# A change to a kernel

A Trainium2 kernel in raw Bass. Each change is traced through the code before it is run; then its result is given, and at the end why.

## The inputs

From the reference program:

~~~python
kernel_name = 'mk_gps_d2_gnn_r8_18c931'
~~~

The reference program's inputs, by name, type and shape:

~~~text
x: float32 [6250, 256]
src: int32 [100000]
dst: int32 [100000]
edge_weight: float32 [100000]
L0_gnn_W_l: float32 [256, 256]
L0_gnn_b_l: float32 [256]
L0_gnn_W_r: float32 [256, 256]
L0_gnn_b_r: float32 [256]
L0_gnn_att: float32 [8, 32]
L0_gnn_bias: float32 [256]
L0_mix_Wq: float32 [256, 256]
L0_mix_bq: float32 [256]
L0_mix_Wk: float32 [256, 256]
L0_mix_bk: float32 [256]
L0_mix_Wv: float32 [256, 256]
L0_mix_bv: float32 [256]
L0_mix_Wfc: float32 [256, 256]
L0_mix_bfc: float32 [256]
L0_ffn_Wg: float32 [256, 8]
L0_ffn_bg: float32 [8]
L0_ffn_W1: float32 [8, 256, 512]
L0_ffn_b1: float32 [8, 512]
L0_ffn_W2: float32 [8, 512, 256]
L0_ffn_b2: float32 [8, 256]
L1_gnn_W1: float32 [256, 64]
L1_gnn_b1: float32 [64]
L1_gnn_W2: float32 [64, 256]
L1_gnn_b2: float32 [256]
L1_mix_w_qkv: float32 [256, 768]
L1_mix_b_qkv: float32 [768]
L1_mix_kln_g: float32 [32]
L1_mix_kln_b: float32 [32]
L1_mix_vln_g: float32 [32]
L1_mix_vln_b: float32 [32]
L1_mix_w1: float32 [256, 256]
L1_mix_b1: float32 [256]
L1_mix_w2: float32 [256, 256]
L1_mix_b2: float32 [256]
L1_ffn_gate_w: float32 [256, 8]
L1_ffn_gate_b: float32 [8]
L1_ffn_w1: float32 [8, 256, 1024]
L1_ffn_b1: float32 [8, 1024]
L1_ffn_w2: float32 [8, 1024, 256]
L1_ffn_b2: float32 [8, 256]
~~~

## The kernel

This version passes the check below. Parts that the changes do not touch are left out, as marked.

~~~python
from contextlib import ExitStack
import numpy as np
import concourse.bass as bass
from concourse import mybir
ALU = mybir.AluOpType
ACT = mybir.ActivationFunctionType
AX = mybir.AxisListType
F32 = mybir.dt.float32
BF16 = mybir.dt.bfloat16
I32 = mybir.dt.int32
U32 = mybir.dt.uint32
U8 = mybir.dt.uint8
P = 128
N = 6250
D = 256
# ... lines 16 to 44 left out
NE = 8
# ... lines 46 to 49 left out
F1 = 1024
CAP = -(-5 * N // (4 * NE))
CT = (CAP + P - 1) // P
# ... lines 53 to 83 left out
    last = min(n for _, _, n in stages) // unroll
# ... lines 85 to 95 left out
def at_least(k, n):
    return not isinstance(k, int) or k >= n
# ... lines 98 to 106 left out
def edge_steps(nc, m, a):
    with ExitStack() as ctx:
        def sb(name, shape, dt=F32):
            return ctx.enter_context(nc.sbuf_tensor("es_" + name, shape, dt))
        def ps(name):
            return ctx.enter_context(nc.psum_tensor("es_" + name, [P, 512], F32))
# ... lines 113 to 162 left out
        with nc.Block(no_gpsimd_drain=True) as block:
            @block.sync
            def _(sp):
                tiles = a["dst"][0:(NT - 1) * P].rearrange("(t e) -> e t", e=P)
                sp.dma_start(ends[:, 0, 0:NT - 1], tiles[0:1, :], allow_slow_non_contiguous=True).then_inc(endsin, 16)
                sp.dma_start(ends[:, 1, 0:NT - 1], tiles[P - 1:P, :], allow_slow_non_contiguous=True).then_inc(endsin, 16)
# ... lines 169 to 181 left out
                sp.dma_start(m.btab_d.rearrange("(j p) -> p j", p=P), bint[:, :], allow_slow_non_contiguous=True).then_inc(stored, 16)
                sp.wait_ge(planned, 3)
                sp.dma_start(m.ptab_d.rearrange("(j p) -> p j", p=P), pint[:, :], allow_slow_non_contiguous=True).then_inc(stored, 16)
                sp.wait_ge(planned, 4)
                sp.dma_start(m.stab_d.rearrange("(j p) -> p j", p=P), sint[:, :], allow_slow_non_contiguous=True).then_inc(stored, 16)
                sp.wait_ge(planned, 5)
                sp.dma_start(m.need_d.rearrange("(j p) -> p j", p=P), nint[:, :], allow_slow_non_contiguous=True).then_inc(stored, 16)
# ... lines 189 to 387 left out
def projection_weights(nc, m, ctx):
    def sb(name, shape):
        return ctx.enter_context(nc.sbuf_tensor("pn_" + name, shape, F32))
    m.flb = ctx.enter_context(nc.sbuf_tensor("es_flb", [P, SJ, P], BF16))
    m.projections = (sb("wl", [P, KC, LW]), sb("wr", [P, KC, LW]), sb("wlt", [P, KC, D]), sb("wrt", [P, KC, D]),
                     sb("bl", [P, LW]), sb("br", [P, LW]), sb("bcol", [P, 2, KC]), sb("attc", [P, KC]))
def load_projections(act, m, a):
# ... lines 395 to 398 left out
    for out, w in ((bl[:, 0:D], "L0_gnn_b_l"), (br[:, 0:D], "L0_gnn_b_r")):
        act.dma_start(out, a[w].partition_broadcast(P)).then_inc(m.weighted, 16)
    for out, w in ((bcol[:, 0, :], "L0_gnn_b_l"), (bcol[:, 1, :], "L0_gnn_b_r")):
        act.dma_start(out, a[w].rearrange("(c p) -> p c", p=P), allow_slow_non_contiguous=True).then_inc(m.weighted, 16)
    act.dma_start(attc[:, :], a["L0_gnn_att"].rearrange("h c -> (h c)").rearrange("(c p) -> p c", p=P), allow_slow_non_contiguous=True).then_inc(m.weighted, 16)
def project_nodes(nc, m, a):
    with ExitStack() as ctx:
        def sb(name, shape, dt=F32):
            return ctx.enter_context(nc.sbuf_tensor("pn_" + name, shape, dt))
# ... lines 408 to 419 left out
        bank = [ctx.enter_context(nc.psum_tensor(f"pn_bank{i}", [P, 512], F32)) for i in range(8)]
# ... lines 421 to 427 left out
        with nc.Block() as block:
            @block.sync
            def _(sp):
# ... lines 431 to 435 left out
                sp.dma_start(m.need, ends_of_groups, allow_slow_non_contiguous=True).then_inc(m.stored, 16)
# ... lines 437 to 565 left out
def score_edges(nc, m, a):
    with ExitStack() as ctx:
        def sb(name, shape, dt=F32):
            return ctx.enter_context(nc.sbuf_tensor("se_" + name, shape, dt))
        def ps(name, shape, dt=F32):
            return ctx.enter_context(nc.psum_tensor("se_" + name, shape, dt))
# ... lines 572 to 589 left out
        with nc.Block() as block:
# ... lines 591 to 605 left out
            def _(sp):
                def load_locals(h, u, r):
# ... lines 608 to 612 left out
                    sp.dma_start(dlb[:, u // 2, :], m.dlr_d[bass.ds(g * GS, GS), :].rearrange("k e -> (k e)").partition_broadcast(P))\
# ... lines 614 to 689 left out
            def _(act):
                act.dma_start(attb[:, :], a["L0_gnn_att"].rearrange("h c -> (h c)").partition_broadcast(P)).then_inc(s["att_in"], 16)
# ... lines 692 to 702 left out
                for g in range(CH + late):
                    spread(g, g % 2, g // 2)
                    if g >= late:
                        c = g - late
                        act.dma_start(key[c * H:(c + 1) * H, :], kd[c].partition_broadcast(H)).then_inc(s["keys"], 16)
# ... lines 708 to 728 left out
def normalise_edges(nc, m, a):
    with ExitStack() as ctx:
        def sb(name, shape, dt=F32):
            return ctx.enter_context(nc.sbuf_tensor("ne_" + name, shape, dt))
        cols, carry, fix = sb("cols", [P, 4]), sb("carry", [P, 2]), sb("fix", [P, 4])
        rows = sb("rows", [1, 6, 2, P])
        bank = [ctx.enter_context(nc.psum_tensor(f"ne_bank{i}", [P, 512], F32)) for i in range(4)]
# ... lines 736 to 741 left out
        fold = [ctx.enter_context(nc.psum_tensor(f"ne_fold{i}", [P, 512], F32)) for i in range(4)]
# ... lines 743 to 749 left out
        with nc.Block() as block:
# ... lines 751 to 776 left out
            def _(sp):
# ... lines 778 to 781 left out
                sp.dma_start(bq[:, :], a["L0_mix_bq"].rearrange("(c p) -> p c", p=P), allow_slow_non_contiguous=True).then_inc(s["weights"], 16)
                sp.dma_start(m.fbias[:, :], a["L0_gnn_bias"].partition_broadcast(P)).then_inc(s["weights"], 16)
                sp.dma_start(bfc[:, :], a["L0_mix_bfc"].partition_broadcast(P)).then_inc(s["weights"], 16)
# ... lines 785 to 949 left out
def aggregate_edges(nc, m, a):
    with ExitStack() as ctx:
        def sb(name, shape, dt=F32):
            return ctx.enter_context(nc.sbuf_tensor("ae_" + name, shape, dt))
# ... lines 954 to 957 left out
        sums = ctx.enter_context(nc.psum_tensor("ae_sums", [P, BANKS, 512], F32))
# ... lines 959 to 1042 left out
def expert_weights0(nc, m, ctx):
    FC = F0 // P
    m.w1_0 = m.big0[:, 0:KC * NE * F0].rearrange("p (c n) -> p c n", c=KC)
    m.b1_0 = m.big0[:, KC * NE * F0:KC * NE * F0 + NE * FC]
    n = NS * H // (NE * D)
    rest = ctx.enter_context(nc.sbuf_tensor("w2_0", [P, FC - n, NE * D], F32))
    m.w2_0 = [m.ex[:, c * NE * D:(c + 1) * NE * D] for c in range(n)] + [rest[:, c, :] for c in range(FC - n)]
    m.b2_0 = ctx.enter_context(nc.sbuf_tensor("b2_0", [P, NE, D], F32))
# ... lines 1051 to 1055 left out
def attend_and_route0(nc, m, a):
    with ExitStack() as ctx:
        def sb(name, shape, dt=F32):
            return ctx.enter_context(nc.sbuf_tensor("ar_" + name, shape, dt))
# ... lines 1060 to 1078 left out
        bank = [ctx.enter_context(nc.psum_tensor(f"ar_bank{i}", [P, 512], F32)) for i in range(8)]
        s = {n: m.sem("ar_" + n) for n in ("weights masks sqrt chain mixed res_ready stat var std "
                                           "xn_ready xt_made xt_ready g_made g_back counted totals t_ready f_ready slots sent0 sent1 sent2 "
                                           "experts biases ended blanked").split()}
# ... lines 1083 to 1092 left out
        with nc.Block(no_gpsimd_drain=True) as block:
            @block.sync
            def _(sp):
                for k in range(NB):
# ... lines 1097 to 1101 left out
                    if k == 2:
                        sp.dma_start(wg[:, :, :], a["L0_ffn_Wg"].rearrange("(c p) n -> p c n", p=P)).then_inc(s["weights"], 16)
                        sp.dma_start(bg[:, :], a["L0_ffn_bg"].partition_broadcast(P)).then_inc(s["weights"], 16)
                sp.wait_ge(s["mixed"], NB)
                for e in range(NE):
                    sp.dma_start(m.b2_0[:, e, :], a["L0_ffn_b2"][e].partition_broadcast(P)).then_inc(s["biases"], 16)
# ... lines 1108 to 1116 left out
                sp.wait_ge(s["biases"], 16 * NE)
# ... lines 1118 to 1225 left out
                    V.tensor_tensor(both[:, :, :], mask1[:, :, :], mask2[:, :, :], ALU.add).then_inc(s["counted"], 1)
# ... lines 1227 to 1318 left out
            def _(act):
# ... lines 1320 to 1337 left out
                act.dma_start(m.b1_0, a["L0_ffn_b1"].rearrange("e (f p) -> p (e f)", p=P), allow_slow_non_contiguous=True)\
# ... lines 1339 to 1391 left out
def experts0(nc, m, a):
    with ExitStack() as ctx:
        def sb(name, shape, dt=F32):
            return ctx.enter_context(nc.sbuf_tensor("e0_" + name, shape, dt))
        FC = F0 // P
        w1, b1, w2, b2 = m.w1_0, m.b1_0, m.w2_0, m.b2_0
# ... lines 1398 to 1400 left out
        ht, y = sb("ht", [P, 2, FC, UN]), sb("y", [P, 2, 2, D])
        bank = [ctx.enter_context(nc.psum_tensor(f"e0_bank{i}", [P, 512], F32)) for i in range(8)]
# ... lines 1403 to 1408 left out
        with nc.Block(no_gpsimd_drain=True) as block:
# ... lines 1410 to 1421 left out
            def _(dve):
# ... lines 1423 to 1438 left out
                def bias2(j, u, r):
# ... lines 1440 to 1445 left out
                    V.tensor_tensor(y[:, u, :, :], y_ps[u][:, :].rearrange("p (t d) -> p t d", t=2),
                                    b2[:, bass.ds(e, 1), :].to_broadcast([P, 2, D]), ALU.add).then_inc(s["y_ready"], 1)
# ... lines 1448 to 1460 left out
            def _(act):
# ... lines 1462 to 1466 left out
                def gelu(j, u, r):
# ... lines 1468 to 1470 left out
                    for f in range(FC):
                        if f % 2 == 0:
                            act.wait_ge(s["h_made"], 2 * j + f // 2 + 1)
                        nc.scalar.activation(ht[:, u, f, :], hidden(u, f), ACT.Gelu, bias=b1[:, bass.ds(e * FC + f, 1)])\
# ... lines 1475 to 1477 left out
            def _(pe):
# ... lines 1479 to 1487 left out
                def up(j, u, r):
                    pe.wait_ge(s["w_ready"], j + 1)
                    pe.wait_ge(s["xt_ready"], j + 1)
                    if at_least(j, 2):
                        pe.wait_ge(s["ht_ready"], FC * (j - 1))
                    for f in range(FC):
# ... lines 1494 to 1499 left out
                def down(j, u, r):
# ... lines 1501 to 1503 left out
                    pe.wait_ge(s["ht_ready"], FC * (j + 1))
                    if at_least(j, 2):
                        pe.wait_ge(s["y_ready"], j - 1)
                    for t in range(2):
                        for c in range(FC):
                            last = nc.tensor.matmul(y_ps[u][:, t * D:(t + 1) * D], ht[:, u, c, t * P:(t + 1) * P], w2[c][:, bass.ds(e * D, D)],
                                                    start=(c == 0), stop=(c == FC - 1))
                    last.then_inc(s["y_made"], 1)
                pipeline(pe, T0, 2, (0, turn), (1, up), (2, down))
def combine_and_project(nc, m, a):
    with ExitStack() as ctx:
        def sb(name, shape, dt=F32):
            return ctx.enter_context(nc.sbuf_tensor("cp_" + name, shape, dt))
# ... lines 1517 to 1521 left out
        bank = [ctx.enter_context(nc.psum_tensor(f"cp_bank{i}", [P, 512], F32)) for i in range(6)]
# ... lines 1523 to 1630 left out
def convolve(nc, m, a, which):
    with ExitStack() as ctx:
        def sb(name, shape, dt=F32):
            return ctx.enter_context(nc.sbuf_tensor(f"v{which}_" + name, shape, dt))
        NR = NG // 2
        rows = m.big0[:, 2 * NB * MH:2 * NB * MH + RING * MH].rearrange("p (r n) -> p r n", n=MH)
        oh = sb("oh", [P, 2, GS, P])
        xt = sb("xt", [P, D])
        bank = [ctx.enter_context(nc.psum_tensor(f"v{which}_bank{i}", [P, 512], F32)) for i in range(8)]
        s = {n: m.sem(f"v{which}_" + n) for n in "in0 in1 tiles_in oh_ready summed added started xt_in weights".split()}
        landed = [s["in0"], s["in1"]]
        iota = bank[3 + which][:, 0:P]
        table = m.t_d.rearrange("b p n -> (b p) n")
        if which == 0:
            wkv, bkv = sb("wkv", [P, KC, 2, H, HC]), sb("bkv", [P, 2, H, HC])
            wmean, bmean = sb("wmean", [P, KC, 2, H]), sb("bmean", [P, 2, H])
            kvb, sq = sb("kvb", [P, 2, H, HC]), sb("sq", [P, 2, H, HC])
            var, std, rstd = sb("var", [P, 2, H]), sb("std", [P, 2, H]), sb("rstd", [P, 2, H])
            kn, vn = sb("kn", [P, KC, P + 1]), sb("vn", [P, D])
            b1row = sb("b1row", [P, MH])
            s.update({n: m.sem("v0_" + n) for n in ("chain centred kv_made kvb_ready squared summed16 var_ready std_ready rstd_ready "
                                                    "kn_ready kv_used scaled biased table stored sums_out").split()})
            mixed = s["kv_made"]
        else:
            w2, b2 = sb("w2", [P, KC, D]), sb("b2", [P, D])
            ht, xb = sb("ht", [P, KC, P]), sb("xb", [P, D])
            wqt, w1 = sb("wqt", [P, KC, D]), sb("w1", [P, KC, D])
            bq, b1 = sb("bq", [P, KC]), sb("b1", [P, KC])
            kg, kb = sb("kg", [P, HC]), sb("kb", [P, HC])
            vg, vb = sb("vg", [P, 1]), sb("vb", [P, 1])
            kvt, sk, kvw = sb("kvt", [P, KC, P]), sb("sk", [P, KC, P]), sb("kvw", [P, KC, D])
            t_ps, m2_ps = (bank[i][:, :].rearrange("p (c d) -> p c d", c=KC) for i in (5, 6))
            s.update({n: m.sem("v1_" + n) for n in ("ht_made ht_ready out_made xn_ready xb_ready mixed res_ready "
                                                    "fold_in chain kvt t_made t_back m2_made folded emptied later").split()})
            mixed = s["ht_made"]
        with nc.Block() as block:
            @block.gpsimd
            def _(pool):
                for g in range(TG):
                    if g >= 2:
                        pool.wait_ge(landed[g % 2], 16 * GS * (g // 2))
                        pool.sem_inc(s["tiles_in"], 1)
                    if g + NB // GS + 2 > RING // GS:
                        pool.wait_ge(s["summed"], g + NB // GS + 2 - RING // GS)
                    for t in range(g * GS, min((g + 1) * GS, NT)):
                        nc.gpsimd.indirect_dma_start(rows[:, t % RING, :], None, table,
                                                     bass.IndirectOffsetOnAxis(ap=m.srct[:, t:t + 1], axis=0)).then_inc(landed[g % 2], 16)
                for g in (TG - 2, TG - 1):
                    pool.wait_ge(landed[g % 2], 16 * (GS * (g // 2) + min(GS, NT - g * GS)))
                    pool.sem_inc(s["tiles_in"], 1)
            @block.sync
            def _(sp):
                if which == 0:
                    w = a["L1_mix_w_qkv"].rearrange("(c p) (h t d) -> c t p h d", p=P, h=H, t=3)
                    b = a["L1_mix_b_qkv"].rearrange("(h t d) -> t h d", h=H, t=3)
                    for t in range(2):
                        for c in range(KC):
                            sp.dma_start(wkv[:, c, t, :, :], w[c, 1 + t]).then_inc(s["weights"], 16)
                        sp.dma_start(bkv[:, t, :, :], b[1 + t].partition_broadcast(P)).then_inc(s["weights"], 16)
                    sp.dma_start(b1row[:, :], a["L1_gnn_b1"].partition_broadcast(P)).then_inc(s["weights"], 16)
                else:
                    for out, v in ((kg[:, :], a["L1_mix_kln_g"].partition_broadcast(P)), (kb[:, :], a["L1_mix_kln_b"].partition_broadcast(P)),
                                   (wqt[:, :, :], a["WqT1"].rearrange("(c p) n -> p c n", p=P)),
                                   (w1[:, :, :], a["L1_mix_w1"].rearrange("(c p) n -> p c n", p=P))):
                        sp.dma_start(out, v).then_inc(s["fold_in"], 16)
                    for h in range(P // HC):
                        o = slice(h * HC, (h + 1) * HC)
                        for out, v in ((vg, "L1_mix_vln_g"), (vb, "L1_mix_vln_b")):
                            sp.dma_start(out[o, :], a[v].rearrange("(p c) -> p c", c=1), allow_slow_non_contiguous=True).then_inc(s["fold_in"], 16)
                    sp.dma_start(b1[:, :], a["L1_mix_b1"].rearrange("(c p) -> p c", p=P), allow_slow_non_contiguous=True).then_inc(s["fold_in"], 16)
                    for h in range(H):
                        p0 = h * HC % P
                        sp.dma_start(bq[p0:p0 + HC, h * HC // P:h * HC // P + 1],
                                     a["L1_mix_b_qkv"][3 * h * HC:(3 * h + 1) * HC].rearrange("(p c) -> p c", c=1),
                                     allow_slow_non_contiguous=True).then_inc(s["fold_in"], 16)
                    sp.dma_start(w2[:, :, :], a["L1_mix_w2"].rearrange("(c p) n -> p c n", p=P)).then_inc(s["weights"], 16)
                    sp.dma_start(b2[:, :], a["L1_mix_b2"].partition_broadcast(P)).then_inc(s["weights"], 16)
                    sp.wait_ge(s["emptied"], 1)
                    sp.dma_start(m.last_w2[0:MH, :], a["L1_gnn_W2"]).then_inc(s["later"], 16)
# ... lines 1710 to 1722 stand in the diff
                        sp.dma_start(m.t_d[7 * c:7 * c + 7].rearrange("b p n -> p b n"), m.table[:, 7 * c:7 * c + 7, :]).then_inc(s["stored"], 16)
                    sp.wait_ge(s["stored"], 16 * (NB // 7))
            @block.vector
            def _(dve):
                V = nc.vector
                if which == 1:
                    V.memset(m.last_w2[:, :], 0.0).then_inc(s["emptied"], 1)
                V.tensor_copy(iota, m.iota[:, :]).then_inc(s["started"], 1)
                V.tensor_copy(m.agg[:, :, :], m.table[:, :, :]).then_inc(s["started"], 1)
                dve.wait_ge(s["started"], 2)
                if which == 0:
                    c = Chain(dve, s["chain"])
                    dve.wait_ge(s["weights"], 16 * (2 * (KC + 1) + 1))
                    for w, mean in [(wkv[:, q], wmean[:, q]) for q in range(KC)] + [(bkv, bmean)]:
                        for t in range(2):
                            c.did(V.tensor_reduce(mean[:, t, :], w[:, t, :, :], AX.X, ALU.add))
                            c.sync()
                            c.did(V.scalar_tensor_tensor(w[:, t, :, :], mean[:, t, :].unsqueeze(2).to_broadcast([P, H, HC]),
                                                         -1.0 / HC, w[:, t, :, :], ALU.mult, ALU.add))
                    c.sync()
                    V.memset(kn[:, :, P:P + 1], 1.0).then_inc(s["centred"], 1)
                def one_hot(g, u):
                    if at_least(g, 2):
                        dve.wait_ge(s["summed"], g - 1)
                    V.tensor_tensor(oh[:, u, :, :], iota.unsqueeze(1).to_broadcast([P, GS, P]),
                                    m.dl[:, bass.ds(g * GS, GS)].unsqueeze(2).to_broadcast([P, GS, P]),
                                    ALU.is_equal).then_inc(s["oh_ready"], 1)
                def add(g, u):
                    dve.wait_ge(s["summed"], g + 1)
                    blocks = blocks_of(nc, m, mybir.EngineType.DVE, g * GS, GS)
                    for k in range(GS):
                        t = g * GS + k
                        if at_least(t, 1):
                            dve.wait_ge(s["added"], t)
                        V.tensor_tensor(of_block(m.agg, blocks[k]), of_block(m.agg, blocks[k]), bank[u][:, k * MH:(k + 1) * MH],
                                        ALU.add).then_inc(s["added"], 1)
                def variance(k, u, r):
                    dve.wait_ge(s["squared"], k + 1)
                    V.tensor_reduce(var[:, :, :], sq[:, :, :, :], AX.X, ALU.add).then_inc(s["summed16"], 1)
                    dve.wait_ge(s["summed16"], k + 1)
                    if at_least(k, 1):
                        dve.wait_ge(s["std_ready"], k)
                    V.tensor_scalar(var[:, :, :], var[:, :, :], 1.0 / HC, EPS, ALU.mult, ALU.add).then_inc(s["var_ready"], 1)
                def scale(k, u, r):
                    dve.wait_ge(s["std_ready"], k + 1)
                    if at_least(k, 1):
                        dve.wait_ge(s["kv_used"], k)
                        dve.wait_ge(s["kn_ready"], 2 * k)
                    V.reciprocal(rstd[:, :, :], std[:, :, :]).then_inc(s["rstd_ready"], 1)
                    dve.wait_ge(s["rstd_ready"], k + 1)
                    wide = rstd[:, :, :].unsqueeze(3).to_broadcast([P, 2, H, HC])
                    V.tensor_tensor(kn[:, :, 0:P].rearrange("p c (h d) -> p c h d", d=HC),
                                    kvb[:, 0, :, :].rearrange("p (c h) d -> p c h d", c=KC),
                                    rstd[:, 0, :].rearrange("p (c h) -> p c h", c=KC).unsqueeze(3).to_broadcast([P, KC, H // KC, HC]),
                                    ALU.mult).then_inc(s["kn_ready"], 1)
                    V.tensor_tensor(vn[:, :].rearrange("p (h d) -> p h d", d=HC), kvb[:, 1, :, :], wide[:, 1],
                                    ALU.mult).then_inc(s["kn_ready"], 1)
                def add_bias(k, u, r):
                    dve.wait_ge(s["kv_made"], k + 1)
                    if at_least(k, 1):
                        dve.wait_ge(s["kn_ready"], 2 * k)
                    V.tensor_tensor(kvb[:, :, :, :].rearrange("p t h d -> p (t h d)"), bank[2][:, :],
                                    bkv[:, :, :, :].rearrange("p t h d -> p (t h d)"), ALU.add).then_inc(s["kvb_ready"], 1)
                def normalise(k, u, r):
                    if at_least(k, 1):
                        dve.wait_ge(s["res_ready"], k)
                    V.tensor_scalar(xb[:, :], of_block(m.acc, k)[:, 0:D], m.mean[:, bass.ds(k, 1)], m.rstd[:, bass.ds(k, 1)],
                                    ALU.subtract, ALU.mult).then_inc(s["xn_ready"], 1)
                    dve.wait_ge(s["xn_ready"], k + 1)
                    V.tensor_tensor(xb[:, :], xb[:, :], b2[:, :], ALU.add).then_inc(s["xb_ready"], 1)
                def finish(k, u, r):
                    dve.wait_ge(s["xb_ready"], k + 1)
                    dve.wait_ge(s["out_made"], k + 1)
                    V.tensor_tensor(xb[:, :], xb[:, :], bank[3][:, 0:D], ALU.add).then_inc(s["mixed"], 1)
                    dve.wait_ge(s["mixed"], k + 1)
                    res = of_block(m.acc, k)[:, 0:D]
                    V.tensor_tensor(res, res, xb[:, :], ALU.add).then_inc(s["res_ready"], 1)
# ... lines 1800 to 1815 left out
                def fold():
# ... lines 1817 to 1837 left out
                    V.tensor_tensor(m.c2[:, :], b1[:, :], bank[7][:, 0:KC], ALU.add).then_inc(s["folded"], 1)
# ... lines 1839 to 1945 left out
def finish_and_route1(nc, m, a):
    with ExitStack() as ctx:
        def sb(name, shape, dt=F32):
            return ctx.enter_context(nc.sbuf_tensor("fr_" + name, shape, dt))
# ... lines 1950 to 1963 left out
        bank = [ctx.enter_context(nc.psum_tensor(f"fr_bank{i}", [P, 512], F32)) for i in range(8)]
# ... lines 1965 to 1976 left out
        with nc.Block(no_gpsimd_drain=True) as block:
            @block.sync
            def _(sp):
                for g in range(NGR):
                    b0, b1 = G * g, min(G * g + G, NB - 1)
                    sp.wait_ge(s["res_ready"], G * (g + 1))
                    sp.dma_start(m.out[b0 * P:b1 * P, :].rearrange("(b p) d -> p b d", p=P), m.acc[:, b0:b1, 0:D]).then_inc(s["res_out"], 16)
# ... lines 1984 to 2152 left out
            def _(act):
                w1_, w2_ = weights1(m)
                loads = [(w1_[:, e, c, :], a["L1_ffn_w1"][e, c * P:(c + 1) * P, :]) for e in range(2) for c in range(KC)]
                loads += [(w2_[:, e, f, :], a["L1_ffn_w2"][e, f * P:(f + 1) * P, :]) for e in range(2) for f in range(F1 // P)]
# ... lines 2157 to 2192 left out
                            act.wait_ge(s["l_in"], g - 1)
                            nc.scalar.activation(gap[:, :, :], gap[:, :, :], ACT.Exp).then_inc(s["exped"], 1)
                    if g < NGR:
                        act.wait_ge(s["var"], g + 1)
                        nc.scalar.activation(m.tmp1[:, G * g:G * g + G], m.tmp0[:, G * g:G * g + G], ACT.Sqrt).then_inc(s["std"], 1)
                        normal(g)
                act.wait_ge(s["experts"], 16 * len(loads))
            @block.tensor
            def _(pe):
                def turn(k):
                    pe.wait_ge(s["u_ready"], k // G + 1)
                    if k >= 2:
                        pe.wait_ge(s["ut_ready"], k - 1)
                    nc.tensor.matmul(bank[k % 2][:, 0:P], us[:, k // G % 2, k % G, :], m.ident[:, :], start=True, stop=True).then_inc(s["ut_made"], 1)
                def project(k):
                    pe.wait_ge(s["ut_ready"], k + 1)
                    if k >= 2:
                        pe.wait_ge(s["res_ready"], k - 1)
                    nc.tensor.matmul(bank[2 + k % 2][:, 0:D], ut[:, k % 4, :], w2[:, :], start=True, stop=True).then_inc(s["made"], 1)
                def turn_normal(k):
                    if k >= 2:
                        pe.wait_ge(s["xt_ready"], k - 1)
                    if k % G == 0:
                        keep_warm(nc, bank[4 + k % 2][:, 0:D], m.ident[:, :], w2[:, :], 6)
                    pe.wait_ge(s["xn_ready"], k + 1)
                    for q in range(KC):
                        last = nc.tensor.transpose(bank[4 + k % 2][:, q * P:(q + 1) * P],
                                                   disp[k // G % DG][:, k % G, q * P:(q + 1) * P], m.ident[:, :])
                    last.then_inc(s["xt_made"], 1)
                def gate(k):
                    g, i = k // G, k % G
                    pe.wait_ge(s["xt_ready"], k + 1)
                    if i == 0 and g >= 1:
                        pe.wait_ge(s["g_back"], g)
                    for q in range(KC):
                        last = nc.tensor.matmul(gates(g)[:, i, :], xt[:, k % 4, q * P:(q + 1) * P], wg[:, q, :],
                                                start=(q == 0), stop=(q == KC - 1))
                    last.then_inc(s["g_made"], 1)
                pe.wait_ge(s["ones"], 2)
                for k in range(4):
                    turn(k)
                project(0)
                def rank(g):
                    pe.wait_ge(s["counted"], g + 1)
                    if g >= 2:
                        pe.wait_ge(s["slots"], g - 1)
                    flat = mask[:, :, :].rearrange("p b e -> p (b e)")
                    nc.tensor.matmul(ranks(g), tri[:, :], flat, start=True, stop=True)
                    nc.tensor.matmul(totals(g), m.ones[:, :], flat, start=True, stop=True).then_inc(s["totals"], 1)
                for g in range(NGR + 2):
                    for k in range(G * g, G * g + G):
                        if k + 4 < NB:
                            turn(k + 4)
                        if k + 1 < NB:
                            project(k + 1)
                        if 1 <= g <= NGR:
                            turn_normal(k - G)
                            if k > G * g:
                                gate(k - G - 1)
                        if g >= 2 and k % G == CHOSEN - 1:
                            rank(g - 2)
                    if 1 <= g <= NGR:
                        gate(G * g - 1)
def weights1(m):
    W, at = KC * F1, NB * MH
    return (m.big0[:, at:at + 2 * W].rearrange("p (u c f) -> p u c f", u=2, c=KC),
            m.big0[:, at + 2 * W:at + 4 * W].rearrange("p (u f d) -> p u f d", u=2, d=D))
def load_expert_weights1(eng, m, a, u, e, loaded):
    w1, w2 = weights1(m)
    eng.dma_start(w1[:, u, :, :], a["L1_ffn_w1"][bass.ds(e, 1)].rearrange("a (c p) f -> p (a c) f", p=P)).then_inc(loaded, 16)
    eng.dma_start(w2[:, u, :, :], a["L1_ffn_w2"][bass.ds(e, 1)].rearrange("a (f p) d -> p (a f) d", p=P)).then_inc(loaded, 16)
def experts1(nc, m, a):
    with ExitStack() as ctx:
        def sb(name, shape, dt=F32):
            return ctx.enter_context(nc.sbuf_tensor("e1_" + name, shape, dt))
        FC, UT = F1 // P, CT // 2
        UR = UT * P
# ... lines 2270 to 2276 stand in the diff
        ht, y = sb("ht", [P, FC, UR]), sb("y", [P, 2, UT, D])
        idx = sb("idx", [P, 2, UT], U32)
        consts, bad = sb("consts", [P, 3]), sb("bad", [P, 3, UT, D], mybir.dt.uint8)
        bank = [ctx.enter_context(nc.psum_tensor(f"e1_bank{i}", [P, 512], F32)) for i in range(8)]
        xt_ps, h_ps, y_ps = bank[0:2], bank[2:5], bank[5:8]
        s = {n: m.sem("e1_" + n) for n in ("biases w0 w1 x0 x1 x2 x3 y0 y1 xt_made xt_ready h_made h_ready down "
                                           "y_made y_ready indexed finished issued chain").split()}
        w_in, y_out = [s["w0"], s["w1"]], [s["y0"], s["y1"]]
        x_in = [s[f"x{u}"] for u in range(4)]
# ... lines 2286 to 2299 stand in the diff
                        load_expert_weights1(sp, m, a, u, e, w_in[u])
                pipeline(sp, NU, 4, (0, load))
            @block.gpsimd
            def _(pool):
                def scatter(j, v, r):
                    u = v % 2
                    pool.wait_ge(s["indexed"], j + 1)
                    pool.sem_inc(s["issued"], 1)
                    pool.wait_ge(s["finished"], j + 1)
                    pool.sem_inc(s["issued"], 1)
                    for t in range(UT):
                        nc.gpsimd.indirect_dma_start(m.out, bass.IndirectOffsetOnAxis(ap=idx[:, u, t:t + 1], axis=0),
                                                     y[:, u, t, :], None, bounds_check=N - 1, oob_is_err=False).then_inc(y_out[u], 16)
                pipeline(pool, NU, 4, (0, scatter))
                for u in range(2):
                    pool.wait_ge(y_out[u], 16 * UT * NU // 2)
            @block.vector
            def _(dve):
                V = nc.vector
                def turned(j, v, r):
                    dve.wait_ge(s["xt_made"], j + 1)
                    if at_least(j, 1):
                        dve.wait_ge(s["h_made"], FC * j)
                    if v % 2 == 0:
                        if at_least(j, 4):
                            dve.wait_ge(s["h_ready"], FC * (j - 2))
                        V.tensor_copy(b1e[:, v // 2, :], of_block(b1, 2 * r + v // 2))
                    for q in range(KC):
                        V.tensor_copy(xt[:, q, :], xt_ps[q][:, :]).then_inc(s["xt_ready"], 1)
                def finish(j, v, r):
# ... lines 2330 to 2335 stand in the diff
                    V.tensor_copy(idx[:, u, :], xs[v][:, :, RW - 1]).then_inc(s["indexed"], 1)
                    dve.wait_ge(s["y_ready"], UT * (j + 1))
                    c.at(j)
                    yu = y[:, u, :, :]
                    c.did(V.tensor_tensor(yu, yu, xs[v][:, :, 2 * D].unsqueeze(2).to_broadcast([P, UT, D]), ALU.mult))
                    c.sync()
                    c.did(V.tensor_tensor(bad[:, 0], yu, yu, ALU.not_equal))
                    c.did(V.tensor_scalar(bad[:, 1], yu, FMAX, None, ALU.is_gt))
                    c.did(V.tensor_scalar(bad[:, 2], yu, -FMAX, None, ALU.is_lt))
                    for i in range(3):
                        c.sync()
                        dve.sem_inc(s["issued"], 1)
                        c.did(V.copy_predicated(yu, bad[:, i], consts[:, i:i + 1].unsqueeze(2).to_broadcast([P, UT, D])))
                    c.sync()
                    V.tensor_tensor(yu, xs[v][:, :, D:2 * D], yu, ALU.add).then_inc(s["finished"], 1)
                c = Chain(dve, s["chain"])
                for i, v in enumerate((0.0, 10000.0, -10000.0)):
# ... lines 2353 to 2359 stand in the diff
                def relu(j, v, r):
                    if at_least(j, 1):
                        act.wait_ge(s["down"], j)
                    act.wait_ge(s["xt_ready"], KC * (j + 1))
                    for f in range(FC):
                        act.wait_ge(s["h_made"], FC * j + f + 1)
                        nc.scalar.activation(ht[:, f, 0:used[v % 2]], h_ps[f % 2][:, 0:used[v % 2]], ACT.Relu,
                                             bias=b1e[:, v // 2, f:f + 1]).then_inc(s["h_ready"], 1)
                pipeline(act, NU, 4, (0, relu))
            @block.tensor
            def _(pe):
                def turn(j, v, r):
                    pe.wait_ge(x_in[v], 16 * (r + 1))
                    if at_least(j, 1):
                        pe.wait_ge(s["xt_ready"], KC * j)
                    for q in range(KC):
                        for t in range(UT):
                            last = nc.tensor.transpose(xt_ps[q][:, t * P:(t + 1) * P], xs[v][:, t, q * P:(q + 1) * P], m.ident[:, :])
                    last.then_inc(s["xt_made"], 1)
                def up(j, v, r):
                    u, n = v // 2, used[v % 2]
                    if v % 2 == 0 and at_least(j, 4):
                        pe.wait_ge(w_in[u], 32 * r)
                    pe.wait_ge(s["xt_ready"], KC * (j + 1))
                    for f in range(FC):
                        if f >= 2 or at_least(j, 1):
                            pe.wait_ge(s["h_ready"], FC * j + f - 1)
                        for q in range(KC):
                            last = nc.tensor.matmul(h_ps[f % 2][:, 0:n], w1[:, u, q, f * P:(f + 1) * P], xt[:, q, 0:n],
                                                    start=(q == 0), stop=(q == KC - 1))
                        last.then_inc(s["h_made"], 1)
                def down(j, v, r):
                    u = v // 2
                    pe.wait_ge(s["h_ready"], FC * (j + 1))
                    for t in range(UT):
                        if t >= 2 or at_least(j, 1):
                            pe.wait_ge(s["y_ready"], UT * j + t - 1)
                        for f in range(FC):
                            last = nc.tensor.matmul(y_ps[(UT * v + t) % 2][:, 0:D], ht[:, f, t * P:(t + 1) * P], w2[:, u, f, :],
                                                    start=(f == 0), stop=(f == FC - 1))
                        last.then_inc(s["y_made"], 1)
                    nc.tensor.transpose(xt_ps[0][0:1, 0:P], m.ident[:, 0:1], m.ident[:, :]).then_inc(s["down"], 1)
                pipeline(pe, NU, 4, (1, up), (0, turn), (1, down))
def memory(nc, ctx):
    m = Chip()
    def sb(name, shape, dt=F32):
        return ctx.enter_context(nc.sbuf_tensor(name, shape, dt))
    def dram(name, shape, dt=F32):
        return nc.dram_tensor(name, shape, dt).ap()
    m.live = []
    def sem(name):
        m.live.append(nc.alloc_semaphore(name=name))
        return m.live[-1]
    m.sem = sem
    m.src_p, m.dst_p, m.w_p = dram("src_p", [EP], I32), dram("dst_p", [EP], I32), dram("w_p", [EP])
    m.btab_d, m.key_d = dram("btab_d", [SPAD], I32), dram("key_d", [SPAD, P])
    m.dlr_d = dram("dlr_d", [SPAD, P], BF16)
    m.xnt_d, m.xl_d = dram("xnt_d", [NB, P, D]), dram("xl_d", [NB, P, LW])
    m.ident, m.iota, m.ones = sb("ident", [P, P]), sb("iota", [P, P]), sb("ones", [P, P])
    tabs = sb("tabs", [4, NS], I32)
    m.btab, m.stab, m.need, m.ptab = tabs[0:1, :], tabs[1:2, :], tabs[2:3, 0:NG], tabs[3:4, :]
    m.last = sb("last", [1, NB], I32)
    m.need_d = dram("need_d", [SPAD], I32)
    m.bint, m.sint, m.nint = sb("bint", [P, SJ], I32), sb("sint", [P, SJ], I32), sb("nint", [P, SJ], I32)
    m.pint = sb("pint", [P, SJ], I32)
    m.src, m.dl = sb("src_steps", [P, NS], U32), sb("dl_steps", [P, NS])
    m.w = sb("w_steps", [P, NS])
    m.srct = sb("src_tiles", [P, NT], U32)
    m.stab_d, m.ptab_d = dram("stab_d", [SPAD], I32), dram("ptab_d", [SPAD], I32)
    m.buf0_d, m.y0_d = dram("buf0_d", [NE * REG + UN, TW]), dram("y0_d", [2 * NP, D])
    m.buf1_d = dram("buf1_d", [NE * CT * P, RW])
    m.dinv, m.prob, m.st, m.e8 = sb("dinv", [P, NB]), sb("prob", [P, NB]), sb("st", [P, NB, 6]), sb("e8", [P, NE])
    m.slots, m.erow, m.etab = sb("slots", [P, 2, NB], U32), sb("erow", [P, T0]), sb("etab", [1, T0], I32)
    m.rrow, m.rtab = sb("rrow", [1, T0]), sb("rtab", [1, T0], I32)
    m.xj_d = dram("xj_d", [2 * NG, P, GS // 2 * LW])
    m.ex = sb("ex", [P, NS * H])
    m.mean, m.rstd = sb("mean", [P, NB]), sb("rstd", [P, NB])
    m.tmp0, m.tmp1 = sb("tmp0", [P, NB]), sb("tmp1", [P, NB])
    m.kvt, m.bd = sb("kvt", [P, KC, P]), sb("bd", [P, KC, P])
    gram = sb("gram", [P, KC * (D + 1)])
    m.gram = gram[:, :].rearrange("p (c n) -> p c n", c=KC)
    m.t_d = dram("t_d", [NB, P, MH])
    m.m2, m.c2 = sb("m2", [P, KC, D]), sb("c2", [P, KC])
    m.big0, m.big1 = sb("big0", [P, 2 * CL]), sb("big1", [P, 2 * CL + 8])
    m.agg = m.big0[:, 0:NB * MH].rearrange("p (b n) -> p b n", n=MH)
    m.table = m.big0[:, NB * MH:2 * NB * MH].rearrange("p (b n) -> p b n", n=MH)
    return m
def build(nc, a, out):
    with ExitStack() as ctx:
        m = memory(nc, ctx)
        m.out = out
        with ExitStack() as proj:
            projection_weights(nc, m, proj)
            edge_steps(nc, m, a)
            project_nodes(nc, m, a)
            end_stage(nc, m)
        with ExitStack() as ffn:
            m.m0 = ffn.enter_context(nc.sbuf_tensor("mixing", [P, KC, D], F32))
            m.fbias = ffn.enter_context(nc.sbuf_tensor("mixing_bias", [P, D], F32))
            with ExitStack() as marks:
                m.run = marks.enter_context(nc.sbuf_tensor("run", [P, CL + 8], BF16))
                m.ends = marks.enter_context(nc.sbuf_tensor("ends_of_rows", [P, 2], F32))
                spare = P + CL + 2 * GS * LW
                m.first = m.big1[:, spare:spare + CL // 4].bitcast(U8)
                m.final = m.big1[:, 0:CL // 4].bitcast(U8)
                score_edges(nc, m, a)
                end_stage(nc, m)
                normalise_edges(nc, m, a)
                end_stage(nc, m)
            aggregate_edges(nc, m, a)
            end_stage(nc, m)
            expert_weights0(nc, m, ffn)
            attend_and_route0(nc, m, a)
            experts0(nc, m, a)
        combine_and_project(nc, m, a)
        end_stage(nc, m)
        convolve(nc, m, a, 0)
        end_stage(nc, m)
        with ExitStack() as last:
# ... lines 2479 to 2488 stand in the diff
    for name, turned in TURNED.items():
        arrays[turned] = np.ascontiguousarray(np.asarray(inputs[name]).T)
    qkv = np.asarray(inputs["L1_mix_w_qkv"]).reshape(D, H, 3 * HC)
    arrays["WqT1"] = np.ascontiguousarray(qkv[:, :, 0:HC].reshape(D, D).T)
    return arrays
def kernel(**inputs):
    import concourse.bacc as bacc
    from concourse.bass_utils import run_bass_kernel_spmd
    nc = bacc.Bacc("TRN2", target_bir_lowering=False, num_devices=1)
    arrays = laid_out(inputs)
    a = {n: nc.dram_tensor("in_" + n, v.shape, mybir.dt.from_np(v.dtype), kind="ExternalInput").ap() for n, v in arrays.items()}
    out = nc.dram_tensor("out", (N, D), F32, kind="ExternalOutput").ap()
    build(nc, a, out)
    r = run_bass_kernel_spmd(nc, [{"in_" + n: v for n, v in arrays.items()}], core_ids=[0])
    return r.results[0]["out"]
~~~

## The check

Each version is built for the chip and then run in the instruction-level simulator with its race detector on. The run must end, and the outputs must be finite and agree with the reference within bounds. A version can fail by a data race, a semaphore race, a deadlock, NaN or inf, wrong values, a read of memory that it has not written, or a refusal by the build. The simulator fills memory that was never written with NaN and refuses most reads of bytes that still belong to an earlier tile.

## Change 1, to the kernel above

~~~diff
--- before.py
+++ after.py
@@ -1710,13 +1710,15 @@
                     sp.dma_start(m.last_w2[MH:MH + 1, :], a["L1_gnn_b2"].rearrange("(a n) -> a n", a=1)).then_inc(s["later"], 16)
                     sp.dma_start(m.last_wg[:, :, :], a["L1_ffn_gate_w"].rearrange("(c p) n -> p c n", p=P)).then_inc(s["later"], 16)
                     sp.dma_start(m.last_bg[:, :], a["L1_ffn_gate_b"].partition_broadcast(P)).then_inc(s["later"], 16)
+                    sp.dma_start(m.last_b1[:, :, :], a["L1_ffn_b1"].rearrange("e (f p) -> p e f", p=P), allow_slow_non_contiguous=True)\
+                        .then_inc(s["later"], 16)
                 def load(k, u, r):
                     if at_least(k, 1):
                         sp.wait_ge(mixed, k)
                     sp.dma_start(xt[:, :], block_rows(m.xnt_d, k)).then_inc(s["xt_in"], 16)
                 pipeline(sp, NB, 1, (0, load))
                 if which == 1:
-                    sp.wait_ge(s["later"], 64)
+                    sp.wait_ge(s["later"], 80)
                 if which == 0:
                     for c in range(NB // 7):
                         sp.wait_ge(s["table"], c + 1)
@@ -2270,7 +2272,7 @@
         used = (UR, CAP - UR)
         NU = 2 * NE
         w1, w2 = weights1(m)
-        b1, b2 = sb("b1", [P, NE, FC]), sb("b2", [P, NE, D])
+        b1, b2 = m.last_b1, sb("b2", [P, NE, D])
         b1e = sb("b1e", [P, 2, FC])
         room = [m.ex[:, i * UT * RW:(i + 1) * UT * RW] for i in range(3)] + [m.big0[:, 0:UT * RW]]
         xs, xt = [one.rearrange("p (t d) -> p t d", d=RW) for one in room], sb("xt", [P, KC, UR])
@@ -2286,14 +2288,13 @@
         with nc.Block(no_gpsimd_drain=True) as block:
             @block.sync
             def _(sp):
-                sp.dma_start(b1[:, :, :], a["L1_ffn_b1"].rearrange("e (f p) -> p e f", p=P), allow_slow_non_contiguous=True)\
-                    .then_inc(s["biases"], 16)
-                sp.dma_start(b2[:, :, :].rearrange("p e f -> p (e f)"), a["L1_ffn_b2"].rearrange("e f -> (e f)").partition_broadcast(P))\
-                    .then_inc(s["biases"], 16)
                 def load(j, v, r):
                     if at_least(j, 4):
                         sp.wait_ge(s["finished"], j - 3)
                     sp.dma_start(xs[v], m.buf1_d[bass.ds(j * UR, UR), :].rearrange("(t p) d -> p t d", p=P)).then_inc(x_in[v], 16)
+                    if not at_least(j, 2) and j == 1:
+                        sp.dma_start(b2[:, :, :].rearrange("p e f -> p (e f)"),
+                                     a["L1_ffn_b2"].rearrange("e f -> (e f)").partition_broadcast(P)).then_inc(s["biases"], 16)
                     if v % 2 == 0 and at_least(j, 4):
                         u, e = v // 2, 2 * r + v // 2
                         sp.wait_ge(s["down"], j - 2)
@@ -2330,6 +2331,8 @@
                     e, u = 2 * r + v // 2, v % 2
                     if at_least(j, 2):
                         dve.wait_ge(y_out[u], 16 * UT * (2 * r + v // 2))
+                    if not at_least(j, 1):
+                        dve.wait_ge(s["biases"], 16)
                     for t in range(UT):
                         dve.wait_ge(s["y_made"], UT * j + t + 1)
                         V.tensor_tensor(y[:, u, t, :], y_ps[(UT * v + t) % 2][:, 0:D], of_block(b2, e), ALU.add).then_inc(s["y_ready"], 1)
@@ -2353,7 +2356,6 @@
                     c.did(V.memset(consts[:, i:i + 1], v))
                 c.sync()
                 c.begin(7)
-                dve.wait_ge(s["biases"], 32)
                 pipeline(dve, NU, 4, (0, turned), (1, finish))
             @block.scalar
             def _(act):
@@ -2479,10 +2481,11 @@
             m.last_w2 = last.enter_context(nc.sbuf_tensor("last_w2", [P, D], F32))
             m.last_wg = last.enter_context(nc.sbuf_tensor("last_wg", [P, KC, NE], F32))
             m.last_bg = last.enter_context(nc.sbuf_tensor("last_bg", [P, NE], F32))
+            m.last_b1 = last.enter_context(nc.sbuf_tensor("last_b1", [P, NE, F1 // P], F32))
             convolve(nc, m, a, 1)
             end_stage(nc, m)
             finish_and_route1(nc, m, a)
-        experts1(nc, m, a)
+            experts1(nc, m, a)
 TURNED = {"L0_gnn_W_l": "W_lT", "L0_gnn_W_r": "W_rT", "L0_mix_Wk": "WkT", "L0_mix_Wv": "WvT", "L0_mix_Wfc": "WfcT"}
 def laid_out(inputs):
     arrays = {n: np.ascontiguousarray(v) for n, v in inputs.items() if n not in ("L0_mix_Wk", "L0_mix_Wv", "L0_mix_Wfc")}
~~~

### Trace

1. The diff, hunk by hunk.
 - `convolve`, sync queue, `which == 1`: one more DMA, `L1_ffn_b1` into `m.last_b1`, on `later`. The closing wait goes from 64 to 80.
 - `experts1`: `b1` becomes `m.last_b1` in place of a local tensor `[P, NE, FC]`. `b2` stays local.
 - `experts1`, sync queue: both up-front bias loads go. The `b2` load moves into `load`, under `not at_least(j, 2) and j == 1`, on `biases`.
 - `finish`: gains `wait_ge(s["biases"], 16)` under `not at_least(j, 1)`.
 - Vector queue: `dve.wait_ge(s["biases"], 32)` before the pipeline goes.
 - `build`: allocates `m.last_b1`, `[P, NE, F1 // P]`, and moves `experts1` inside the `last` stack.

2. Count of `later`. The `which == 1` branch increments it for `m.last_w2[0:MH, :]`, `m.last_w2[MH:MH + 1, :]`, `m.last_wg` and `m.last_bg`, which is 4 × 16 = 64, the old constant. The fifth DMA makes 80, the new constant. By the Trainium skill's DMA page only the full count shows that all the data has landed, and a wait for the sum of all five is a full count. The wait stays under `if which == 1`, in the instance that issues the loads. Nothing else printed waits on `later`. Closed.

3. Shape and legality of the new DMA. `F1 // P` = 1024 / 128 = 8, so the destination is 128 × 8 × 8 floats, 256 bytes per partition. The source `e (f p) -> p e f` with p = 128 has the same shape. It is the pattern of the removed load, on the same kind of queue and with the slow flag. Its last dim has a step, so descriptors move single elements: 8192 of them over 16 engines is 512 each, far below the 65,535 limit of the DMA page. Every element of `last_b1` is written, so no unwritten byte is left for a later read.

4. Who may hold the bytes of `last_b1` when the DMA lands? The tensor is allocated in `build` after `convolve(nc, m, a, 0)` and its `end_stage(nc, m)`, and is held by `last`. The tensors of `convolve(..., 1)` are allocated while it lives, so they take other bytes. The DMA stands after `sp.wait_ge(s["emptied"], 1)`, which concerns only `last_w2`; `last_b1` has no memset before it that would need an order. Closed.

5. Does the read of `b1` still follow the write, now that the wait for 32 is gone? `turned` at j = 0 runs `V.tensor_copy(b1e[:, v // 2, :], of_block(b1, 2 * r + v // 2))` with no bias wait. The write is finished on the sync queue by `wait_ge(s["later"], 80)` inside the block of `convolve`. Then come the end of that block, `end_stage(nc, m)`, and the whole of `finish_and_route1` with its own block. The Vector read in `experts1` is two stages later. The line that closes this is the wait for 80, placed before the stage boundary.

6. Is `last_b1` still allocated, under that name, in `experts1`? In the old `build` the call stood outside `with ExitStack() as last`, where the tensor's bytes would have been given back. The new `build` indents the call, so `last` closes only after it. `m.last_b1` is the object that `nc.sbuf_tensor` entered, the same kind as `sb("b1", ...)` returned, so `of_block` takes it as before.

7. Is the `b2` load issued exactly once? `at_least` returns true for any non-integer. For a symbolic j, `not at_least(j, 2)` is false and the comparison is never reached; for integer j = 0 the comparison fails; for j = 1 both parts hold; for 2 and 3 the first fails. So the load exists if j = 1 reaches `load` as a Python integer. Most of `pipeline` is left out, so the peeling is inferred. The same function guards the expert weights with `at_least(j, 4)`. Had j = 0 been symbolic, `load_expert_weights1` would run for e = 0 and bring `w0` to 32 in round 0, and `up` at j = 4, r = 1, waiting for `32 * r` = 32, would pass on the old weights. The kernel before the change is correct only if the first four trips are integers. Then `load(1)` issues the `b2` DMA once and `biases` ends at 16.

8. Does `finish(0)` emit its wait? Its stage has delay 1, so it runs on trip 1 of the Vector pipeline, among the first four trips. With j = 0 an integer, `not at_least(j, 1)` holds and `wait_ge(s["biases"], 16)` precedes the first `of_block(b2, e)`. Later `finish` calls follow on the same engine, behind that wait. `biases` has a single increment of 16 and one wait for 16, so no other increment can meet the wait.

9. Can the new wait close a cycle? The sync queue runs `load(0)`, `load(1)`, the `b2` DMA, `load(2)`, `load(3)`; the first wait on `finished` is in `load(4)`, for 4 − 3 = 1. Nothing before the `b2` DMA depends on `finish`. On the Vector side `turned(1)` precedes `finish(0)` and waits for `xt_made` 2 and `h_made` 8. Those come from `turn(1)` and `up(0)`, and `up(0)` needs `xt_ready` 2 from `turned(0)`. With PE order `up`, `turn`, `down`, trip 1 does `up(0)`, `turn(1)`, `down(0)`. In `up(0)`, f = 2 waits for `h_ready` 1, and `relu(0)` supplies it from `xt_ready` 2 and `h_made` 1. None of them waits on `biases`. No cycle.

10. Did any other engine lean on the old wait for 32? The Scalar engine's `relu` reads `b1e`, which the Vector engine copies before the `xt` copies that raise `xt_ready`; that wait is unchanged. `b2` is read only in `finish`. The last trips, j = 12 to 15, touch neither change except through `of_block` with e up to 7, inside `NE` = 8.

11. Space. `convolve(..., 1)` and `finish_and_route1` grow by 256 bytes per partition. `experts1` gains `last_w2` 1024, `last_wg` 2 × 8 × 4 = 64, `last_bg` 32 and `last_b1` 256, and loses its local 256: 1120 in all. `CL` and `NS` are left out, so the total cannot be formed. The growth is small and remains the open risk.

12. Weighing. The `later` count agrees, the lifetime covers the reads, and the `b2` load is guarded by its own semaphore before first use. The riskiest access is the unguarded Vector read of `m.last_b1` in `turned(0)`, closed by `sp.wait_ge(s["later"], 80)` two stages earlier. What remains is a refusal for space and the unprinted peeling, which the weight counts support. The forecast is a pass.

Verdict before the run: it passes the check (chance of passing: 88 in 100).

### Result

The version passed the check. It also gave the right result on a Trainium2 chip.

## Why change 1 passed

A near version failed with a data race:

~~~text
RaceCondition: Single-core race (core 0)
READ(last_b1) without proper synchronization with prior op WRITE(e1_b2) that updates e1_biases to 16, but this READ only waited on e1_biases >= 0 since its last clear or decrement (116 increments before that are not counted). The prior op is SDMA packets on HWDGE queue of SP (qSPDynamicHW) engines 0,1,2,3,4,5,6,7,8,9,10,11,12,13,14,15 (#1006 on engine 0).
Prior Instruction I-27503 :  SP DMACopy out=[dt.float32@e1_b2_set:[[2048, 128], [1, 2048]]] in=[dt.float32@in_L1_ffn_b2_set:[[0, 128], [1, 2048]]] queue=qSPDynamicHW mode=Copy oob_is_err=True cce_op=AluOpType.bypass single_packet=False ant_dge_precooked=True  update:S[e1_biases]+=16
[cut]
~~~

From that version to this one:

~~~diff
--- before.py
+++ after.py
@@ -2486,5 +2486,5 @@
             end_stage(nc, m)
             finish_and_route1(nc, m, a)
-        experts1(nc, m, a)
+            experts1(nc, m, a)
 TURNED = {"L0_gnn_W_l": "W_lT", "L0_gnn_W_r": "W_rT", "L0_mix_Wk": "WkT", "L0_mix_Wv": "WvT", "L0_mix_Wfc": "WfcT"}
 def laid_out(inputs):
~~~

The change could most easily have broken at the lifetime of `m.last_b1`. The tensor is filled in `convolve` and read in `experts1`, by `V.tensor_copy(b1e[:, v // 2, :], of_block(b1, 2 * r + v // 2))`, with no wait on a load inside that block. Two lines keep it right: `sp.wait_ge(s["later"], 80)` finishes the load two stages earlier, and the indented `experts1(nc, m, a)` keeps the `last` stack open, so the bytes are not handed out again.

The near version differs only in that indentation. There `last` closes before `experts1` allocates, so `sb("b2", [P, NE, D])` may take the same bytes. The message shows that it did: a READ of `last_b1` conflicts with a WRITE of `e1_b2`, the DMA that updates `e1_biases` to 16. `turned` reads `b1` without waiting on `biases`, and the first wait on it stands in `finish`, hence "only waited on e1_biases >= 0". The printed part does not name the reading instruction; the `b1e` copy is the only printed read of `b1` in `experts1`.

The rule comes from the code and the message: an SBUF tensor's bytes belong to it only until its stack closes, and a handle kept in `m` does not extend that.

The trace in hindsight. The forecast was right. Step 6 decided it: `last` now closes after `experts1`, and the near version's race is what the old indentation gives. Step 5 closes the order of the write and the first read.

Step 10 is incomplete in "`b1e`, which the Vector engine copies before the `xt` copies": that copy runs only under `v % 2 == 0`. For odd v the earlier even trip's copy serves, so the conclusion stands.

Recounted: `later` 5 × 16 = 80; 8192 elements over 16 engines, 512 each; growth 1024 + 64 + 32 + 256 − 256 = 1120 bytes.

Steps 7 to 9 rested on the left-out `pipeline`, inferred from the weight counts, and step 5 on the left-out `end_stage`. The pass settles the open space doubt of step 11 and the peeling for this build.

To carry over. When a stage's tensor is replaced by one preloaded in an earlier stage, check that the stack which allocated it stays open through the last read, because tensors allocated after it closes can take its bytes while their loads are unordered with that read.
